# A change to a kernel

A Trainium2 kernel in raw Bass. Each change is traced through the code before it is run; then its result is given, and at the end why.

## The inputs

From the reference program:

~~~python
kernel_name = 'mk_macaron_d1_jaxref_r8_69cd41'
~~~

The reference program's inputs, by name, type and shape:

~~~text
L0_attn_hidden: float32 [8, 512, 128]
L0_attn_W_ctrl: float32 [128, 864]
L0_attn_b_ctrl: float32 [864]
L0_attn_W_block: float32 [64, 2, 2]
L0_attn_qconv_w: float32 [128, 4]
L0_attn_kconv_w: float32 [128, 4]
L0_attn_vconv_w: float32 [128, 4]
L0_attn_rms_m_w: float32 [8]
L0_attn_rms_v_w: float32 [128]
L0_attn_W_out: float32 [256, 128]
L0_attn_b_out: float32 [128]
L0_ffn_router_w: float32 [8, 128]
L0_ffn_gate_w: float32 [8, 512, 128]
L0_ffn_up_w: float32 [8, 512, 128]
L0_ffn_down_w: float32 [8, 128, 512]
~~~

## The kernel

This version passes the check below. Parts that the changes do not touch are left out, as marked.

~~~python
from contextlib import ExitStack
import numpy as np
import concourse.bass as bass
from concourse import mybir
P = 128
B, S, D = 8, 512, 128
H, HD, KT = 16, 8, 4
E, I = 8, 512
# ... lines 9 to 15 stand in the diff
    [0, D, D // 2, D, D, D, D, H, H, D]).tolist()
PAIR_ROWS = 5
HEAD_ROWS = 3 * HD + 2
FIRST = PAIR_ROWS * NPAIR + D
SECOND = HEAD_ROWS * H
# ... lines 21 to 26 left out
L_WB = L_BANG + 1
L_RMSV = L_WB + 4
L_RMSM = L_RMSV + 2
L_BOG = L_RMSM + HD
# ... lines 31 to 37 stand in the diff
TWO_PI_LO = TWO_PI - TWO_PI_HI
ROUND = 1.5 * 2 ** 23
PI_DOWN = 3.1415925
VEC_DOWN = 2.0 ** -20
VEC_CUT = 1e23
VEC_OVER = 2.0 ** 128 * VEC_DOWN ** 2
SCORE_FLOOR = -87.0
# ... lines 45 to 54 stand in the diff
RING_ROUTER2 = RING_ATT + NB * BLOCK_USES
def over(ap, axis, n):
    a = ap.unsqueeze(axis)
    shape = list(a.shape)
    shape[axis] = n
    return a.broadcast_to(shape)
class Chain:
    def __init__(self, eng, sem):
        self.eng, self.sem, self.base, self.k, self.saved = eng, sem, 0, 0, []
    def link(self, ins):
        ins.then_inc(self.sem, 1)
        self.k += 1
        self.eng.wait_ge(self.sem, self.base + self.k)
    def enter(self, i, per):
        self.saved.append((self.base, self.k))
        self.base, self.k = self.base + self.k + i * per, 0
    def leave(self, rounds, per):
        assert self.k == per, (self.k, per)
        self.base, k = self.saved.pop()
        self.k = k + rounds * per
def macaron_kernel(nc, hidden, w_ctrl, lane_consts, w_mem, w_vec, router_wt, gate_wt, up_wt, down_wt, out):
    ctx = ExitStack()
    with ctx:
        def sb(name, shape):
            return ctx.enter_context(nc.sbuf_tensor(name, shape, F32))
        def sem(name):
            return ctx.enter_context(nc.semaphore(name))
        X = sb("X", [P, TILES, D])
        gate_w = sb("gate_w", [P, E, I])
        up_w = sb("up_w", [P, E, I])
        down_w = sb("down_w", [P, E, CH, D])
        ctrl_w = sb("ctrl_w", [P, C_END])
        mem_w = sb("mem_w", [P, HD, 2 * D])
        vec_w = sb("vec_w", [P, 2, 2 * D])
        rout_w = sb("rout_w", [P, E])
# ... lines 90 to 102 stand in the diff
        qkv = region[:, 0:3 * HD * P].rearrange("p (s i t) -> p s i t", s=3, i=HD)
        reads = region[:, 0:HD * P].rearrange("p (t j) -> p t j", j=HD)
        memT = region[:, HD * P:2 * HD * P].rearrange("p (j t) -> p j t", j=HD)
        X0 = 3 * HD * P
        prod_q = region[:, X0:X0 + RD * 64].rearrange("p (t i j) -> p t i j", i=HD, j=HD)
# ... lines 108 to 114 stand in the diff
        qn = raw_f[:, 0:P * HD].rearrange("p (t i) -> p t i", i=HD)
        kb = raw_f[:, P * HD:2 * P * HD].rearrange("p (t i) -> p t i", i=HD)
        tail = sb("tail", [P, 3, HD, KT - 1])
        kx = sb("kx", [P, P, HD + 1])
# ... lines 119 to 123 left out
        upd = sb("upd", [P, 2, BB, P])
        xc = upd[:, :, :, :].rearrange("p c b t -> p (c b t)").rearrange("p (b d) -> p b d", d=D)
# ... lines 126 to 139 left out
        vec_sq = scr[:, :].rearrange("p (c t) -> p c t", t=P)
        rv = sb("rv", [P, B])
        vec_ss = sb("vec_ss", [P, B])
# ... lines 143 to 151 stand in the diff
        dve_step, pool_step = sem("dve_step"), sem("pool_step")
# ... lines 153 to 164 stand in the diff
            sem(n) for n in ("lanes_ready", "ang_reduced", "sincos_ready", "conv_ready", "conv_act",
                             "qk_squared", "qk_ssq", "qk_std"))
        rot_ready, vec_ready, vec_squared = sem("rot_ready"), sem("vec_ready"), sem("vec_squared")
        reads_ready, reads_squared, reads_ssq, reads_std, mem_ready = (
# ... lines 169 to 193 stand in the diff
                return turn[:, u % 2, :]
            def ln_turns(u, layer):
                pe.wait_ge(xn_ready, layer + 1)
                for half in range(2):
                    pe.wait_ge(turn_free, u[0] + half + 1)
                    for b in range(4):
                        last = pe.transpose(turn[:, (u[1] + half) % 2, b * P:(b + 1) * P],
                                            xc[:, 4 * half + b, :], ident)
                    last.then_inc(turned, 1)
            def router(u0, layer0, phase):
                with pe.Fori(0, NB) as n:
                    ln_turns((u0 + 4 * n, u0), layer0 + n)
                    pe.wait_ge(xnT_ready, 2 * (layer0 + n + 1))
                    for half in range(2):
                        pe.wait_ge(turn_free, u0 + 4 * n + 2 + half + 1)
                        for b in range(4):
                            t0 = (4 * half + b) * P
                            last = pe.matmul(turn[:, (u0 + half) % 2, b * E:(b + 1) * E],
                                             xnT_cur[:, t0:t0 + P], rout_w[:, :], start=True, stop=True)
# ... lines 213 to 248 stand in the diff
                    U = RING_ATT + n * BLOCK_USES
                    ln_turns((U, RING_ATT), NB + n)
                    pe.wait_ge(xnT_ready, 2 * (NB + n + 1))
                    s = RING_ATT + 2
                    for b in range(B):
                        for half in range(2):
                            pe.wait_ge(turn_free, U + 2 + 2 * b + half + 1)
                            c0, width = ((0, FIRST), (FIRST, SECOND))[half]
                            pe.matmul(turn[:, (s + half) % 2, 0:width], xnT_cur[:, b * P:(b + 1) * P],
                                      ctrl_w[:, c0:c0 + width], start=True, stop=True).then_inc(turned, 1)
                    pe.wait_ge(ctrl_ready, 2 * B * (n + 1))
                    u = 2 + 2 * B
                    def lane_group(u, cols):
                        pe.wait_ge(turn_free, U + u + 1)
                        for k, col in enumerate(cols):
                            last = pe.transpose(turn[0:P, (RING_ATT + u) % 2, k * P:(k + 1) * P], col, ident)
                        last.then_inc(turned, 1)
# ... lines 266 to 281 left out
                    for half in range(2):
                        pe.wait_ge(turn_free, U + u + 1)
                        for k in range(2):
                            for c in range(2):
                                last = pe.matmul(turn[:, (RING_ATT + u) % 2, 2 * k:2 * k + 2],
                                                 vec_sq[:, c * BB + 2 * half + k, :],
                                                 lc[:, L_PAIR:L_PAIR + 2], start=(c == 0), stop=(c == 1))
                        last.then_inc(turned, 1)
                        u += 1
                    pe.wait_ge(mem_ready, n + 1)
                    for bp in range(BB):
                        pe.wait_ge(turn_free, U + u + 1)
# ... lines 294 to 298 left out
                        for c in range(2):
                            last = pe.matmul(turn[:, bk, 2 * D:4 * D], vec_cut[:, c * BB + bp, :],
                                             vec_w[:, c, :], start=(c == 0), stop=(c == 1))
                        last.then_inc(turned, 1)
# ... lines 303 to 312 left out
        def _(act):
            def ln_part(layer, n8):
                act.wait_ge(centered, layer + 1)
                act.activation(sq, xc, ACT.Square).then_inc(squared, 1)
                act.wait_ge(var_ready, layer + 1)
                act.activation(stats[:, 1, :], stats[:, 0, :], ACT.Sqrt, bias=eps_ln,
                               scale=1.0 / D).then_inc(std_ready, 1)
            def router(u0, layer0, phase):
                with act.Fori(0, NB) as n:
# ... lines 322 to 329 stand in the diff
                        act.sem_inc(turn_free, 1)
                    for half in range(2):
                        act.wait_ge(turned, u0 + 4 * n + 2 + half + 1)
                        act.activation(router_tmp[:, 0, ds(n * B + half * 4, 4), :],
                                       turn[:, (u0 + half) % 2, 0:4 * E].rearrange("p (b e) -> p b e", e=E),
# ... lines 335 to 349 stand in the diff
                    ln_part(NB + n, None)
                    for half in range(2):
                        act.wait_ge(turned, U + half + 1)
                        act.activation(xnT_cur[:, half * 4 * P:(half + 1) * 4 * P],
                                       turn[:, (RING_ATT + half) % 2, :], ACT.Copy).then_inc(xnT_ready, 1)
                        act.wait_ge(xnT_ready, 2 * (NB + n) + half + 1)
                        act.sem_inc(turn_free, 1)
                    act.wait_ge(att_free, n + 1)
                    for b in range(B):
                        for half in range(2):
                            act.wait_ge(turned, U + 2 + 2 * b + half + 1)
                            src = turn[:, (RING_ATT + half) % 2, :]
                            if half == 0:
                                act.activation(pair_rows[:, :, b, :], src[:, 0:FIRST - D].rearrange(
                                    "p (r m) -> p r m", m=NPAIR), ACT.Copy)
                                last = act.activation(gate[:, b, :], src[:, FIRST - D:FIRST], ACT.Copy)
                            else:
                                last = act.activation(head_rows[:, :, b, :], src[:, 0:SECOND].rearrange(
                                    "p (r h) -> p r h", h=H), ACT.Copy)
                            last.then_inc(ctrl_ready, 1)
                            act.wait_ge(ctrl_ready, 2 * (B * n + b) + half + 1)
                            act.sem_inc(turn_free, 1)
                    u = 2 + 2 * B
                    def src(u, k0, k1):
                        return turn[:, (RING_ATT + u) % 2, k0 * P:k1 * P]
                    for part3 in range(3):
                        for i0 in (0, 4):
                            act.wait_ge(turned, U + u + 1)
                            for i in range(4):
                                col = L_BQKV + part3 * HD + i0 + i
                                last = act.activation(raw[:, part3, i0 + i, KT - 1:], src(u, i, i + 1), ACT.Identity,
                                                      bias=lc[:, col:col + 1])
                            last.then_inc(turn_free, 1)
# ... lines 383 to 415 left out
                    for half in range(2):
                        act.wait_ge(turned, U + u + 1)
                        act.activation(vec_ss[:, 4 * half:4 * half + 4], src(u, 0, 4)[:, 0:4], ACT.Copy)
                        act.activation(rv[:, 4 * half:4 * half + 4], src(u, 0, 4)[:, 0:4], ACT.Sqrt, bias=eps_vec,
                                       scale=1.0 / D).then_inc(vstd_ready, 1)
                        act.wait_ge(vstd_ready, 2 * n + half + 1)
                        act.sem_inc(turn_free, 1)
# ... lines 423 to 429 left out
                    for bp in range(BB):
                        act.wait_ge(turned, U + u + 1)
                        act.activation(ym[:, 2 * bp:2 * bp + 2, :],
                                       src(u, 0, 2).rearrange("p (b d) -> p b d", d=D), ACT.Copy)
                        for b2 in range(2):
                            last = act.activation(yv[:, 2 * bp + b2, :], src(u, 2 + b2, 3 + b2), ACT.Copy,
                                                  scale=rv[:, 2 * bp + b2:2 * bp + b2 + 1])
                        last.then_inc(y_ready, 1)
                        act.wait_ge(y_ready, BB * n + bp + 1)
                        act.sem_inc(turn_free, 1)
# ... lines 440 to 446 left out
            router(RING_ROUTER2, 2 * NB, 1)
            experts(1)
        @block.vector
# ... lines 450 to 458 stand in the diff
                dve.wait_ge(std_ready, layer + 1)
                link(dve.reciprocal(stats[:, 3, :], stats[:, 1, :]))
                dve.tensor_tensor(xc, xc, over(stats[:, 3, :], 2, D), ALU.mult).then_inc(xn_ready, 1)
            def router(u0, layer0, phase):
# ... lines 463 to 474 stand in the diff
                link(dve.tensor_reduce(top, lg, AX.X, ALU.max))
                link(dve.tensor_tensor(z, lg, per_tile(top), ALU.subtract))
                dve.tensor_scalar(z, z, SCORE_FLOOR, None, ALU.max).then_inc(shifted, 1)
                dve.wait_ge(shifted, phase + 1)
                def pick(m, scores):
                    link(dve.tensor_reduce(top, scores, AX.X, ALU.max))
                    link(dve.tensor_tensor(m, scores, per_tile(top), ALU.is_equal))
                    link(dve.tensor_tensor(m, m, over(order[:, :], 1, TILES), ALU.mult))
                    link(dve.tensor_reduce(top, m, AX.X, ALU.max))
                    link(dve.tensor_tensor(m, m, per_tile(top), ALU.is_equal))
# ... lines 485 to 529 stand in the diff
                dve.wait_ge(ctrl_ready, 2 * B * (n + 1))
                dve.tensor_tensor(gate[:, :, :], gate[:, :, :], over(lc[:, L_BOG:L_BOG + D], 1, B),
                                  ALU.add).then_inc(og_biased, 1)
                link(dve.tensor_copy(raw[:, :, :, 0:KT - 1], tail[:, :, :, :]))
                u = 2 + 2 * B + 6
                dve.wait_ge(turn_free, U + u + RING_CREDIT)
                for j in range(KT):
                    for s in range(3):
                        for i in range(HD):
                            col = L_CONV + (s * HD + i) * KT + j
                            w = lc[:, col:col + 1]
                            src = raw[:, s, i, j:j + P]
                            dst = qkv[:, s, i, :]
                            if j == 0:
                                if s == 0 and i == 0:
                                    dve.wait_ge(turned, U + 2 + 2 * B + 12)
                                last = dve.tensor_scalar(dst, src, w, None, ALU.mult)
                            else:
                                last = dve.scalar_tensor_tensor(dst, src, w, dst, ALU.mult, ALU.add)
                    if j < KT - 1:
                        link(last)
                    else:
                        last.then_inc(conv_ready, 1)
                link(dve.tensor_copy(tail[:, :, :, :], raw[:, :, :, P:P + KT - 1]))
                dve.wait_ge(turn_free, U + 2 + 2 * B + 12 + RING_CREDIT)
# ... lines 555 to 560 left out
                dve.tensor_scalar(cos_a[:, :], cos_a[:, :], np.pi / 2, None, ALU.add).then_inc(ang_reduced, 1)
                dve.wait_ge(qk_squared, n + 1)
                dve.tensor_reduce(norms[:, :, :], qk_sq.rearrange("p s i t -> p s t i"), AX.X,
                                  ALU.add).then_inc(qk_ssq, 1)
# ... lines 565 to 575 left out
                for c in range(2):
# ... lines 577 to 582 left out
                    u0, u1 = (upd[:, k].rearrange("p b t -> p (b t)") for k in range(2))
                    dve.scalar_tensor_tensor(r0, part[:, 0, :], -1.0, u0, ALU.mult, ALU.mult)
                    last = dve.tensor_tensor(r1, part[:, 1, :], u1, ALU.mult)
# ... lines 586 to 589 left out
                for half in range(P // HT):
# ... lines 591 to 593 left out
                    per = 4
# ... lines 595 to 617 left out
                dve.sem_inc(reads_ready, 1)
                dve.wait_ge(reads_squared, n + 1)
                dve.tensor_reduce(norms[:, 0, :], reads_sq, AX.X, ALU.add).then_inc(reads_ssq, 1)
                dve.wait_ge(reads_std, n + 1)
                link(dve.reciprocal(norms[:, 0, :], norms[:, 0, :]))
                dve.tensor_tensor(memT.rearrange("p j t -> p t j"), reads, over(norms[:, 0, :], 2, HD),
                                  ALU.mult).then_inc(mem_ready, 1)
# ... lines 625 to 627 left out
                dve.tensor_tensor(rv[:, :], rv[:, :], vec_ss[:, :], ALU.mult).then_inc(rv_ready, 1)
# ... lines 629 to 635 left out
                dve.sem_inc(att_free, 1)
# ... lines 637 to 641 left out
            dve.memset(tail[:, :, :, :], 0.0)
            dve.memset(states[:, 0, 0:HD, :], 0.0)
            dve.memset(kx[:, :, HD], 1.0)
# ... lines 645 to 654 stand in the diff
            for j in range(HD):
                dve.tensor_scalar(mem_w[:, j, :], mem_w[:, j, :], lc[:, L_RMSM + j:L_RMSM + j + 1], None, ALU.mult)
            for c in range(2):
                last = dve.tensor_scalar(vec_w[:, c, :], vec_w[:, c, :], lc[:, L_RMSV + c:L_RMSV + c + 1], None,
                                         ALU.mult)
            link(last)
            dve.sem_inc(att_free, 1)
# ... lines 662 to 668 left out
            experts(1)
        @block.gpsimd
        def _(pool):
# ... lines 672 to 677 stand in the diff
                pool.wait_ge(att_free, n + 1)
                pool.nop(nofuse=True)
                chain.enter(n, PER)
                link(pool.tensor_copy(vec[:, 0, :], vec[:, P, :]))
                pool.nop(nofuse=True)
                with pool.Fori(0, P) as t:
# ... lines 684 to 689 left out
                    c_t = cand[:, :, :, ds(t, 1)].rearrange("p c b t -> p c (b t)")
                    link(pool.tensor_tensor(nxt, vsum[:, :, :], c_t, ALU.add))
                chain.leave(P, 3)
# ... lines 693 to 698 stand in the diff
    lanes_bh = lambda a: np.tile(a, (B, 1))
    lanes_bp = lambda a: np.tile(a, (2, 1))
    q = bc[C_Q:C_A].reshape(3, H, HD).transpose(1, 0, 2).reshape(H, 3 * HD)
# ... lines 702 to 708 left out
    lc[:, L_WB:L_RMSV] = lanes_bp(x["L0_attn_W_block"].reshape(NPAIR, 4))
    lc[:, L_RMSV:L_RMSM] = lanes_bp(x["L0_attn_rms_v_w"].reshape(NPAIR, 2))
    lc[:, L_RMSM:L_BOG] = x["L0_attn_rms_m_w"]
# ... lines 712 to 718 stand in the diff
    by_head = lambda c0: c0 + np.arange(D).reshape(H, HD).T.ravel()
    return np.concatenate([by_pair(C_UG), np.arange(C_ANG, C_CAND), by_pair(C_CAND), np.arange(C_OG, C_END),
                           by_head(C_Q), by_head(C_K), by_head(C_V), np.arange(C_A, C_OG)])
# ... lines 722 to 751 left out
~~~

## The check

Each version is built for the chip and then run in the instruction-level simulator with its race detector on. The run must end, and the outputs must be finite and agree with the reference within bounds. A version can fail by a data race, a semaphore race, a deadlock, NaN or inf, wrong values, a read of memory that it has not written, or a refusal by the build. The simulator fills memory that was never written with NaN and refuses most reads of bytes that still belong to an earlier tile.

## Change 1, to the kernel above

~~~diff
--- before.py
+++ after.py
@@ -9,7 +9,13 @@
 CH = I // P
 NB = S // P
 TILES = NB * B
-G = TILES // 4
+TOP_K = 2
+TOK = TILES * P
+SLOT_TILES = TOK * TOP_K // P + E
+R = 8
+GATHER_LOOPS = SLOT_TILES // R
+ADD_TILES = R // TOP_K
+ADD_LOOPS = TILES // ADD_TILES
 NPAIR = D // 2
 BB = B // 2
 C_UG, C_ANG, C_CAND, C_Q, C_K, C_V, C_A, C_BE, C_OG, C_END = np.cumsum(
@@ -31,7 +37,10 @@
 L_BOUT = L_BOG + D
 L_ID = L_BOUT + D
 L_PAIR = L_ID + P
-L_END = L_PAIR + 2
+L_IOTA = L_PAIR + 2
+L_TOK = L_IOTA + P
+L_TRI = L_TOK + TILES
+L_END = L_TRI + P
 LN_EPS, RMS_EPS, NORM_EPS = 1e-5, 1e-6, 1e-12
 TWO_PI = 2 * np.pi
 TWO_PI_HI = 6.28125
@@ -45,10 +54,15 @@
 ALU = mybir.AluOpType
 ACT = mybir.ActivationFunctionType
 F32 = mybir.dt.float32
+U32 = mybir.dt.uint32
+I32 = mybir.dt.int32
 AX = mybir.AxisListType
 ds = bass.ds
-RING_CREDIT, H_CREDIT, DOWN_CREDIT, ACC_CREDIT, COPY_CREDIT = 2, 2, 4, 2, 1
-ROUTER_USES = 4 * NB + 1
+RING_CREDIT = 2
+ROWS_CREDIT = R
+X_CREDIT, UP_CREDIT, SILU_CREDIT, H_CREDIT, TURN_CREDIT, HT_CREDIT, DOWN_CREDIT, EO_CREDIT = 1, 2, 2, 2, 2, 2, 2, 1
+STORES = 4
+ROUTER_USES = 4 * NB + 3
 BLOCK_USES = 2 + 16 + 12 + 2 + 4
 RING_ROUTER1 = 0
 RING_ATT = ROUTER_USES
@@ -90,13 +104,24 @@
         lc = sb("lc", [P, L_END])
         ident = lc[:, L_ID:L_ID + P]
         ones = sb("ones", [P, P])
-        xnT_all = sb("xnT_all", [P, TILES * P])
         xnT_cur = sb("xnT_cur", [P, B * P])
         stats = sb("stats", [P, 4, B])
-        tok_w = sb("tok_w", [P, TILES, E])
+        tok_w = sb("tok_w", [P, TOP_K, TILES])
+        place = sb("place", [P, 3, TOP_K, TILES])
+        base_tile = sb("base_tile", [P, 4, E])
+        onehot = sb("onehot", [P, 4, P + SLOT_TILES])
+        slot_of = ctx.enter_context(nc.sbuf_tensor("slot_of", [P, TOP_K, TILES], U32))
+        token_of = ctx.enter_context(nc.sbuf_tensor("token_of", [P, SLOT_TILES], U32))
+        ids_now = ctx.enter_context(nc.sbuf_tensor("ids_now", [P, R], U32))
+        expert_f = sb("expert_f", [P, SLOT_TILES])
+        expert_of = ctx.enter_context(nc.sbuf_tensor("expert_of", [P, SLOT_TILES], I32))
         sums = sb("sums", [P, 4, 2 * E])
-        silu = sb("silu", [P, 2, 4 * P])
-        hT = sb("hT", [P, 4, 4 * P])
+        rows = sb("rows", [P, R, D])
+        xsT = sb("xsT", [P, 2, P])
+        silu = sb("silu", [P, 2, I])
+        hid = sb("hid", [P, 2, I])
+        hT = sb("hT", [P, 2, I])
+        eo = sb("eo", [P, STORES, D])
         region = sb("region", [P, B * C_OG])
         pair_rows = region[:, 0:PAIR_ROWS * B * NPAIR].rearrange("p (r b m) -> p r b m", b=B, m=NPAIR)
         head_rows = region[:, PAIR_ROWS * B * NPAIR:].rearrange("p (r b h) -> p r b h", b=B, h=H)
@@ -108,7 +133,7 @@
         reads_sq = region[:, X0:X0 + HD * P].rearrange("p (t j) -> p t j", j=HD)
         ym = region[:, X0:X0 + B * D].rearrange("p (b d) -> p b d", d=D)
         yv = region[:, X0 + B * D - 0:X0 + 2 * B * D].rearrange("p (b d) -> p b d", d=D)
-        router_tmp = region[:, 0:10 * TILES * E].rearrange("p (k m e) -> p k m e", k=10, e=E)
+        router_tmp = region[:, 0:16 * TILES * E].rearrange("p (k m e) -> p k m e", k=16, e=E)
         gate = sb("gate", [P, B, D])
         raw_f = sb("raw_f", [P, 3 * HD * (P + KT - 1)])
         raw = raw_f[:, :].rearrange("p (s i t) -> p s i t", s=3, i=HD)
@@ -143,9 +168,10 @@
         vec_cut = sb("vec_cut", [P, 2 * BB, P])
         epsv = sb("epsv", [P, 4])
         order = sb("order", [P, E])
-        gate_ps = ctx.enter_context(nc.psum_tensor("gate_ps", [P, 2, 4 * P], F32))
-        up_ps = ctx.enter_context(nc.psum_tensor("up_ps", [P, 2, 4 * P], F32))
-        eo_ps = ctx.enter_context(nc.psum_tensor("eo_ps", [P, 2, 4, D], F32))
+        gate_ps = ctx.enter_context(nc.psum_tensor("gate_ps", [P, 2, I], F32))
+        up_ps = ctx.enter_context(nc.psum_tensor("up_ps", [P, 2, I], F32))
+        xt_ps = ctx.enter_context(nc.psum_tensor("xt_ps", [P, 4 * P], F32))
+        eo_ps = ctx.enter_context(nc.psum_tensor("eo_ps", [P, 4 * P], F32))
         turn = ctx.enter_context(nc.psum_tensor("turn", [P, 2, 4 * P], F32))
         x_in, c_in, w_in, e_in, x_out = sem("x_in"), sem("c_in"), sem("w_in"), sem("e_in"), sem("x_out")
         consts_ready = sem("consts_ready")
@@ -153,12 +179,20 @@
         centered, squared, var_ready, std_ready, xn_ready = (
             sem(n) for n in ("centered", "squared", "var_ready", "std_ready", "xn_ready"))
         turned, turn_free = sem("turned"), sem("turn_free")
-        xnT_ready, xnT_copied = sem("xnT_ready"), sem("xnT_copied")
+        xnT_ready = sem("xnT_ready")
         logits_ready, shifted, exps_ready, colsums_ready, tokw_ready = (
             sem(n) for n in ("logits_ready", "shifted", "exps_ready", "colsums_ready", "tokw_ready"))
         sums_seen = sem("sums_seen")
-        gate_ready, up_ready, silu_ready, h_ready, down_done, acc_done, group_done = (
-            sem(n) for n in ("gate_ready", "up_ready", "silu_ready", "h_ready", "down_done", "acc_done", "group_done"))
+        masks_ready, prefix_ready, onehot_ready, onehot_used, token_of_ready, slots_ready = (
+            sem(n) for n in ("masks_ready", "prefix_ready", "onehot_ready", "onehot_used", "token_of_ready",
+                             "slots_ready"))
+        x_turned, xsT_ready, gate_ready, up_ready, silu_ready, h_ready, h_turned, hT_ready, down_done, eo_ready = (
+            sem(n) for n in ("x_turned", "xsT_ready", "gate_ready", "up_ready", "silu_ready", "h_ready", "h_turned",
+                             "hT_ready", "down_done", "eo_ready"))
+        xn_stored = sem("xn_stored")
+        rows_in = [sem(f"rows_in{k}") for k in range(R)]
+        eo_stored = [sem(f"eo_stored{k}") for k in range(STORES)]
+        rows_added, group_done = sem("rows_added"), sem("group_done")
         att_free, ctrl_ready, og_biased, gate_sig = (
             sem(n) for n in ("att_free", "ctrl_ready", "og_biased", "gate_sig"))
         lanes_ready, ang_reduced, sincos_ready, conv_ready, conv_act, qk_squared, qk_ssq, qk_std = (
@@ -169,25 +203,40 @@
             sem(n) for n in ("reads_ready", "reads_squared", "reads_ssq", "reads_std", "mem_ready"))
         vstd_ready, rv_ready, y_ready = sem("vstd_ready"), sem("rv_ready"), sem("y_ready")
         block = ctx.enter_context(nc.Block())
-        hid = hidden.rearrange("b (n t) d -> t n b d", t=P)
+        xn_dram = nc.dram_tensor("xn_dram", [TOK, D], F32).ap()
+        eo_dram = nc.dram_tensor("eo_dram", [SLOT_TILES * P, D], F32).ap()
+        x_src = hidden.rearrange("b (n t) d -> t n b d", t=P)
         res = out.rearrange("b (n t) d -> t n b d", t=P)
         @block.sync
         def _(sp):
             sp.dma_start(lc[:, :], lane_consts).then_inc(c_in, 16)
             sp.dma_start(rout_w[:, :], router_wt).then_inc(c_in, 16)
             for n in range(NB):
-                sp.dma_start(X[:, n * B:(n + 1) * B, :], hid[:, n]).then_inc(x_in, 16)
+                sp.dma_start(X[:, n * B:(n + 1) * B, :], x_src[:, n]).then_inc(x_in, 16)
             sp.dma_start(gate_w[:, :, :], gate_wt).then_inc(e_in, 16)
             sp.dma_start(up_w[:, :, :], up_wt).then_inc(e_in, 16)
             sp.dma_start(down_w[:, :, :, :], down_wt).then_inc(e_in, 16)
             sp.dma_start(ctrl_w[:, :], w_ctrl).then_inc(w_in, 16)
             sp.dma_start(mem_w[:, :, :], w_mem).then_inc(w_in, 16)
             sp.dma_start(vec_w[:, :, :], w_vec).then_inc(w_in, 16)
-            for g in range(G):
-                sp.wait_ge(group_done, G + g + 1)
-                b0 = 4 * (g % 2)
-                sp.dma_start(res[:, g // 2, b0:b0 + 4], X[:, 4 * g:4 * g + 4, :]).then_inc(x_out, 16)
-            sp.wait_ge(x_out, 16 * G)
+            def experts(phase):
+                for n in range(NB):
+                    sp.wait_ge(xn_ready, 2 * NB * phase + n + 1)
+                    sp.dma_start(xn_dram[n * B * P:(n + 1) * B * P, :].rearrange("(b t) d -> t b d", t=P),
+                                 xc).then_inc(xn_stored, 16)
+                with sp.Fori(0, GATHER_LOOPS) as i:
+                    for k in range(R):
+                        sp.wait_ge(eo_ready, phase * SLOT_TILES + i * R + k + 1 + EO_CREDIT)
+                        sp.dma_start(eo_dram[ds(i * (R * P) + k * P, P), :],
+                                     eo[:, k % STORES, :]).then_inc(eo_stored[k % STORES], 16)
+            experts(0)
+            experts(1)
+            for g in range(ADD_LOOPS):
+                sp.wait_ge(group_done, ADD_LOOPS + g + 1)
+                n, b0 = g * ADD_TILES // B, g * ADD_TILES % B
+                sp.dma_start(res[:, n, b0:b0 + ADD_TILES],
+                             X[:, g * ADD_TILES:(g + 1) * ADD_TILES, :]).then_inc(x_out, 16)
+            sp.wait_ge(x_out, 16 * ADD_LOOPS)
         @block.tensor
         def _(pe):
             def bank(u):
@@ -213,36 +262,81 @@
                         last.then_inc(turned, 1)
                 u = u0 + 4 * NB
                 pe.wait_ge(turn_free, u + 1)
+                pe.wait_ge(masks_ready, phase + 1)
+                masks = router_tmp[:, 5].rearrange("p m e -> p (m e)")
+                pe.matmul(turn[:, u % 2, 0:TILES * E], lc[:, L_TRI:L_TRI + P], masks, start=True, stop=True)
+                pe.matmul(turn[:, u % 2, TILES * E:2 * TILES * E], ones[:, :], masks,
+                          start=True, stop=True).then_inc(turned, 1)
+                u += 1
+                pe.wait_ge(turn_free, u + 1)
                 pe.wait_ge(colsums_ready, phase + 1)
                 pe.matmul(turn[:, u % 2, 0:2 * E], ones[:, :], sums[:, 0, :],
                           start=True, stop=True).then_inc(turned, 1)
+                u += 1
+                pe.wait_ge(turn_free, u + 1)
+                def tokens(i, start=False, stop=False):
+                    for k in range(4):
+                        pe.wait_ge(onehot_ready, phase * TOP_K * TILES + i * 4 + k + 1)
+                        pe.matmul(turn[:, u % 2, 0:SLOT_TILES], onehot[:, k, 0:P], onehot[:, k, P:],
+                                  start=start and k == 0, stop=stop and k == 3,
+                                  skip_group_check=True).then_inc(onehot_used, 1)
+                loops = TOP_K * TILES // 4
+                tokens(0, start=True)
+                with pe.Fori(1, loops - 1) as i:
+                    tokens(i)
+                tokens(loops - 1, stop=True)
+                pe.wait_ge(onehot_used, (phase + 1) * TOP_K * TILES + 4)
+                pe.sem_inc(turned, 1)
             def experts(phase):
+                j0 = phase * SLOT_TILES
                 pe.wait_ge(e_in, 48)
-                pe.wait_ge(xnT_copied, NB * (phase + 1) + COPY_CREDIT)
-                with pe.Fori(0, G) as g:
-                    toks = xnT_all[:, ds(g * 4 * P, 4 * P)]
-                    q0 = (phase * G + g) * E * CH
-                    k0 = (phase * G + g) * E
-                    def down(q):
-                        e, c = q // CH, q % CH
-                        pe.wait_ge(h_ready, q0 + q + 1 + H_CREDIT)
-                        if c == 0:
-                            pe.wait_ge(acc_done, k0 + e + 1)
-                        for t in range(4):
-                            last = pe.matmul(eo_ps[:, e % 2, t, :], hT[:, q % 4, t * P:(t + 1) * P],
-                                             down_w[:, e, c, :], start=(c == 0 and t == 0),
-                                             stop=(c == CH - 1), skip_group_check=True)
-                        last.then_inc(down_done, 1)
-                    for q in range(E * CH):
-                        e, c = q // CH, q % CH
-                        pe.wait_ge(h_ready, q0 + q + 1)
-                        pe.matmul(gate_ps[:, q % 2, :], gate_w[:, e, c * P:(c + 1) * P], toks,
-                                  start=True, stop=True).then_inc(gate_ready, 1)
-                        pe.matmul(up_ps[:, q % 2, :], up_w[:, e, c * P:(c + 1) * P], toks,
-                                  start=True, stop=True).then_inc(up_ready, 1)
-                        if q:
-                            down(q - 1)
-                    down(E * CH - 1)
+                pe.wait_ge(slots_ready, phase + 1)
+                pe.wait_ge(turn_free, phase * (RING_ROUTER2 - RING_ROUTER1) + ROUTER_USES + RING_CREDIT)
+                def turn_rows(i, k):
+                    pe.wait_ge(rows_in[k % R], 16 * (phase * (GATHER_LOOPS + ADD_LOOPS) + i + k // R + 1))
+                    pe.wait_ge(xsT_ready, j0 + i * R + k + X_CREDIT)
+                    pe.transpose(xt_ps[:, 0:P], rows[:, k % R, :], ident).then_inc(x_turned, 1)
+                def gate_up(i, k):
+                    e = pe.value_load(expert_of[0:1, ds(i * R + k, 1)], min_val=0, max_val=E - 1)
+                    pe.wait_ge(xsT_ready, j0 + i * R + k + 1 + X_CREDIT)
+                    pe.wait_ge(silu_ready, j0 + i * R + k + 1)
+                    pe.matmul(gate_ps[:, k % 2, :], xsT[:, k % 2, :],
+                              gate_w[:, ds(e, 1), :].rearrange("p a i -> p (a i)"),
+                              start=True, stop=True).then_inc(gate_ready, 1)
+                    pe.wait_ge(h_ready, j0 + i * R + k + 1)
+                    pe.matmul(up_ps[:, k % 2, :], xsT[:, k % 2, :],
+                              up_w[:, ds(e, 1), :].rearrange("p a i -> p (a i)"),
+                              start=True, stop=True).then_inc(up_ready, 1)
+                def turn_hidden(i, k):
+                    pe.wait_ge(h_ready, j0 + i * R + k + 1 + H_CREDIT)
+                    pe.wait_ge(hT_ready, j0 + i * R + k + 1)
+                    for c in range(CH):
+                        last = pe.transpose(turn[:, k % 2, c * P:(c + 1) * P], hid[:, k % 2, c * P:(c + 1) * P], ident)
+                    last.then_inc(h_turned, 1)
+                def down(i, k):
+                    e = pe.value_load(expert_of[0:1, ds(i * R + k, 1)], min_val=0, max_val=E - 1)
+                    pe.wait_ge(hT_ready, j0 + i * R + k + 1 + HT_CREDIT)
+                    pe.wait_ge(eo_ready, j0 + i * R + k + EO_CREDIT)
+                    for c in range(CH):
+                        last = pe.matmul(eo_ps[:, 0:D], hT[:, k % 2, c * P:(c + 1) * P],
+                                         down_w[:, ds(e, 1), c, :].rearrange("p a d -> p (a d)"),
+                                         start=(c == 0), stop=(c == CH - 1))
+                    last.then_inc(down_done, 1)
+                turn_rows(0, 0)
+                turn_rows(0, 1)
+                gate_up(0, 0)
+                def body(i, last=False):
+                    for k in range(R):
+                        if not last or k + 2 < R:
+                            turn_rows(i, k + 2)
+                        if not last or k + 1 < R:
+                            gate_up(i, k + 1)
+                        turn_hidden(i, k)
+                        down(i, k)
+                with pe.Fori(0, GATHER_LOOPS - 1) as i:
+                    body(i)
+                body(GATHER_LOOPS - 1, last=True)
+                pe.wait_ge(hT_ready, j0 + SLOT_TILES + HT_CREDIT)
             def attention():
                 pe.wait_ge(w_in, 48)
                 with pe.Fori(0, NB) as n:
@@ -322,8 +416,6 @@
                     ln_part(layer0 + n, None)
                     for half in range(2):
                         act.wait_ge(turned, u0 + 4 * n + half + 1)
-                        if half == 0:
-                            act.wait_ge(xnT_copied, phase * NB + n + 1)
                         act.activation(xnT_cur[:, half * 4 * P:(half + 1) * 4 * P],
                                        turn[:, (u0 + half) % 2, :], ACT.Copy).then_inc(xnT_ready, 1)
                         act.wait_ge(xnT_ready, 2 * (layer0 + n) + half + 1)
@@ -335,15 +427,35 @@
                                        ACT.Copy).then_inc(turn_free, 1)
                 act.wait_ge(shifted, phase + 1)
                 act.activation(router_tmp[:, 2], router_tmp[:, 1], ACT.Exp).then_inc(exps_ready, 1)
-                act.wait_ge(turned, u0 + 4 * NB + 1)
-                act.activation(sums[:, 1, :], turn[:, (u0 + 4 * NB) % 2, 0:2 * E], ACT.Copy).then_inc(turn_free, 1)
+                u = u0 + 4 * NB
+                act.wait_ge(turned, u + 1)
+                act.activation(router_tmp[:, 8:10].rearrange("p k m e -> p (k m e)"), turn[:, u % 2, :],
+                               ACT.Copy).then_inc(turn_free, 1)
+                act.wait_ge(turned, u + 2)
+                act.activation(sums[:, 1, :], turn[:, (u + 1) % 2, 0:2 * E], ACT.Copy).then_inc(turn_free, 1)
+                act.wait_ge(turned, u + 3)
+                act.activation(token_of[:, :], turn[:, u % 2, 0:SLOT_TILES], ACT.Copy).then_inc(token_of_ready, 1)
+                act.wait_ge(token_of_ready, phase + 1)
+                act.sem_inc(turn_free, 1)
             def experts(phase):
-                with act.Fori(0, G) as g:
-                    q0 = (phase * G + g) * E * CH
-                    for q in range(E * CH):
-                        act.wait_ge(gate_ready, q0 + q + 1)
-                        act.wait_ge(h_ready, q0 + q + 1)
-                        act.activation(silu[:, q % 2, :], gate_ps[:, q % 2, :], ACT.Silu).then_inc(silu_ready, 1)
+                j0 = phase * SLOT_TILES
+                def gate_silu(i, k):
+                    act.wait_ge(gate_ready, j0 + i * R + k + 1)
+                    act.wait_ge(h_ready, j0 + i * R + k + 1)
+                    act.activation(silu[:, k % 2, :], gate_ps[:, k % 2, :], ACT.Silu).then_inc(silu_ready, 1)
+                def copy_hidden(i, k):
+                    act.wait_ge(h_turned, j0 + i * R + k + 1 + TURN_CREDIT)
+                    act.wait_ge(down_done, j0 + i * R + k + 1)
+                    act.activation(hT[:, k % 2, :], turn[:, k % 2, :], ACT.Copy).then_inc(hT_ready, 1)
+                def body(i, last=False):
+                    for k in range(R):
+                        if not last or k + 1 < R:
+                            gate_silu(i, k + 1)
+                        copy_hidden(i, k)
+                gate_silu(0, 0)
+                with act.Fori(0, GATHER_LOOPS - 1) as i:
+                    body(i)
+                body(GATHER_LOOPS - 1, last=True)
             def attention():
                 with act.Fori(0, NB) as n:
                     U = RING_ATT + n * BLOCK_USES
@@ -450,9 +562,11 @@
         def _(dve):
             chain = Chain(dve, dve_step)
             link = chain.link
-            def layernorm(layer, x_block):
+            def layernorm(layer, x_block, stored=None):
                 link(dve.tensor_reduce(stats[:, 0, :], x_block, AX.X, ALU.add))
                 link(dve.tensor_scalar(stats[:, 2, :], stats[:, 0, :], 1.0 / D, None, ALU.mult))
+                if stored is not None:
+                    dve.wait_ge(xn_stored, 16 * (stored + 1))
                 dve.tensor_tensor(xc, x_block, over(stats[:, 2, :], 2, D), ALU.subtract).then_inc(centered, 1)
                 dve.wait_ge(squared, layer + 1)
                 dve.tensor_reduce(stats[:, 0, :], sq, AX.X, ALU.add).then_inc(var_ready, 1)
@@ -463,12 +577,11 @@
                 chain_per = 3
                 with dve.Fori(0, NB) as n:
                     chain.enter(n, chain_per)
-                    layernorm(layer0 + n, X[:, ds(n * B, B), :])
+                    layernorm(layer0 + n, X[:, ds(n * B, B), :], stored=phase * NB + n)
                     dve.wait_ge(xnT_ready, 2 * (layer0 + n + 1))
-                    dve.tensor_copy(xnT_all[:, ds(n * B * P, B * P)], xnT_cur[:, :]).then_inc(xnT_copied, 1)
                 chain.leave(NB, chain_per)
                 dve.wait_ge(turn_free, u0 + 4 * NB + RING_CREDIT)
-                lg, z, ex, m1, m2, rank, z2, w = (router_tmp[:, k] for k in range(8))
+                lg, z, ex, m1, m2, both, z2, w, before, whole, pos, ping, tmp = (router_tmp[:, k] for k in range(13))
                 top = sums[:, 2:4, :].rearrange("p a e -> p (a e)")
                 def per_tile(a):
                     return over(a, 2, E)
@@ -485,45 +598,109 @@
                 pick(m1, z)
                 link(dve.scalar_tensor_tensor(z2, m1, -1e4, z, ALU.mult, ALU.add))
                 pick(m2, z2)
-                link(dve.tensor_tensor(m1, m1, m2, ALU.add))
+                dve.tensor_tensor(both, m1, m2, ALU.add).then_inc(masks_ready, 1)
+                dve.wait_ge(masks_ready, phase + 1)
                 dve.wait_ge(exps_ready, phase + 1)
-                link(dve.tensor_tensor(w, m1, ex, ALU.mult))
+                link(dve.tensor_tensor(w, both, ex, ALU.mult))
                 link(dve.tensor_reduce(top, w, AX.X, ALU.add))
                 link(dve.reciprocal(top, top))
                 link(dve.tensor_tensor(w, w, per_tile(top), ALU.mult))
                 link(dve.tensor_reduce(sums[:, 0, 0:E], w.rearrange("p m e -> p e m"), AX.X, ALU.add))
-                dve.tensor_reduce(sums[:, 0, E:2 * E], m1.rearrange("p m e -> p e m"), AX.X,
+                dve.tensor_reduce(sums[:, 0, E:2 * E], both.rearrange("p m e -> p e m"), AX.X,
                                   ALU.add).then_inc(colsums_ready, 1)
-                dve.wait_ge(turn_free, u0 + ROUTER_USES + RING_CREDIT)
+                dve.wait_ge(turn_free, u0 + 4 * NB + 1 + RING_CREDIT)
+                link(dve.tensor_tensor(pos, before, whole, ALU.subtract))
+                src, dst = whole, ping
+                step = 1
+                while step < TILES:
+                    dve.tensor_copy(dst[:, 0:step, :], src[:, 0:step, :])
+                    link(dve.tensor_tensor(dst[:, step:, :], src[:, step:, :], src[:, 0:TILES - step, :], ALU.add))
+                    src, dst = dst, (tmp if dst is ping else ping)
+                    step *= 2
+                link(dve.tensor_tensor(pos, pos, src, ALU.add))
+                dve.wait_ge(turn_free, u0 + 4 * NB + 2 + RING_CREDIT)
                 cnt, tot = sums[:, 1, E:2 * E], sums[:, 1, 0:E]
+                need, first, acc, _ = (base_tile[:, k, :] for k in range(4))
+                link(dve.tensor_scalar(need, cnt, P / 2 - 0.5, 1.0 / P, ALU.add, ALU.mult))
+                link(dve.tensor_scalar(need, need, ROUND, None, ALU.add))
+                link(dve.tensor_scalar(need, need, ROUND, None, ALU.subtract))
+                link(dve.memset(first, 0.0))
+                for e in range(1, E):
+                    link(dve.tensor_tensor(first[:, e:e + 1], first[:, e - 1:e], need[:, e - 1:e], ALU.add))
+                link(dve.tensor_scalar(acc, first, float(P), None, ALU.mult))
+                link(dve.tensor_tensor(pos, pos, over(acc, 1, TILES), ALU.add))
                 link(dve.tensor_scalar(cnt, cnt, 1.0, None, ALU.max))
                 link(dve.reciprocal(cnt, cnt))
                 link(dve.scalar_tensor_tensor(tot, tot, 0.5, cnt, ALU.mult, ALU.mult))
-                link(dve.tensor_tensor(tok_w[:, :, :], m1, over(tot, 1, TILES), ALU.mult))
+                for k, m in enumerate((m1, m2)):
+                    link(dve.tensor_tensor(tmp, m, pos, ALU.mult))
+                    link(dve.tensor_reduce(place[:, 0, k, :], tmp, AX.X, ALU.add))
+                    link(dve.tensor_tensor(tmp, m, over(tot, 1, TILES), ALU.mult))
+                    link(dve.tensor_reduce(tok_w[:, k, :], tmp, AX.X, ALU.add))
+                num, tile, row = (place[:, k] for k in range(3))
+                link(dve.tensor_scalar(tile, num, P / 2 - 0.5, 1.0 / P, ALU.subtract, ALU.mult))
+                link(dve.tensor_scalar(tile, tile, ROUND, None, ALU.add))
+                link(dve.tensor_scalar(tile, tile, ROUND, None, ALU.subtract))
+                link(dve.scalar_tensor_tensor(row, tile, -float(P), num, ALU.mult, ALU.add))
+                dve.tensor_copy(slot_of[:, :, :], num)
+                tiles = lc[:, L_IOTA:L_IOTA + SLOT_TILES]
+                link(dve.tensor_scalar(expert_f[:, :], tiles, first[:, 1:2], None, ALU.is_ge))
+                for e in range(2, E):
+                    link(dve.scalar_tensor_tensor(expert_f[:, :], tiles, first[:, e:e + 1], expert_f[:, :],
+                                                  ALU.is_ge, ALU.add))
+                dve.tensor_copy(expert_of[:, :], expert_f[:, :]).then_inc(slots_ready, 1)
+                with dve.Fori(0, TILES // 2) as i:
+                    for k in range(4):
+                        m, c = i * 2 + k // TOP_K, k % TOP_K
+                        dve.wait_ge(onehot_used, phase * TOP_K * TILES + i * 4 + k + 1)
+                        dve.tensor_scalar(onehot[:, k, 0:P], lc[:, L_IOTA:L_IOTA + P], row[:, c, ds(m, 1)], None,
+                                          ALU.is_equal)
+                        dve.tensor_scalar(onehot[:, k, P:], tiles, tile[:, c, ds(m, 1)],
+                                          lc[:, ds(m + L_TOK, 1)], ALU.is_equal, ALU.mult).then_inc(onehot_ready, 1)
             def experts(phase):
-                with dve.Fori(0, G) as g:
-                    q0 = (phase * G + g) * E * CH
-                    k0 = (phase * G + g) * E
-                    for q in range(E * CH):
-                        e, c = q // CH, q % CH
-                        dve.wait_ge(silu_ready, q0 + q + 1)
-                        dve.wait_ge(up_ready, q0 + q + 1)
-                        dve.wait_ge(down_done, q0 + q + 1)
-                        dve.tensor_tensor(hT[:, q % 4, :], silu[:, q % 2, :], up_ps[:, q % 2, :],
-                                          ALU.mult).then_inc(h_ready, 1)
-                        if c == 1 and e > 0:
-                            accumulate(g, k0, q0, e - 1)
-                    accumulate(g, k0, q0, E - 1)
-                    dve.wait_ge(acc_done, k0 + E + ACC_CREDIT)
+                j0 = phase * SLOT_TILES
+                def copy_rows(i, k):
+                    dve.wait_ge(x_turned, j0 + i * R + k + 1 + ROWS_CREDIT)
+                    dve.wait_ge(up_ready, j0 + i * R + k + 1)
+                    dve.tensor_copy(xsT[:, k % 2, :], xt_ps[:, 0:P]).then_inc(xsT_ready, 1)
+                def hidden_product(i, k):
+                    dve.wait_ge(silu_ready, j0 + i * R + k + 1 + SILU_CREDIT)
+                    dve.wait_ge(up_ready, j0 + i * R + k + 1 + UP_CREDIT)
+                    dve.wait_ge(h_turned, j0 + i * R + k + 1)
+                    dve.tensor_tensor(hid[:, k % 2, :], silu[:, k % 2, :], up_ps[:, k % 2, :],
+                                      ALU.mult).then_inc(h_ready, 1)
+                def copy_out(i, k):
+                    dve.wait_ge(down_done, j0 + i * R + k + 1 + DOWN_CREDIT)
+                    dve.wait_ge(eo_stored[k % STORES], 16 * ((j0 + i * R + k) // STORES + 1)
+                                if isinstance(i, int) else i * (16 * R // STORES) + 16 * ((j0 + k) // STORES + 1))
+                    dve.tensor_copy(eo[:, k % STORES, :], eo_ps[:, 0:D]).then_inc(eo_ready, 1)
+                def body(i, last=False):
+                    for k in range(R):
+                        if not last or k + 2 < R:
+                            copy_rows(i, k + 2)
+                        if not last or k + 1 < R:
+                            hidden_product(i, k + 1)
+                        copy_out(i, k)
+                copy_rows(0, 0)
+                copy_rows(0, 1)
+                hidden_product(0, 0)
+                with dve.Fori(0, GATHER_LOOPS - 1) as i:
+                    body(i)
+                body(GATHER_LOOPS - 1, last=True)
+                per = 2
+                with dve.Fori(0, ADD_LOOPS) as i:
+                    chain.enter(i, per)
+                    for k in range(R):
+                        c, t = k // ADD_TILES, k % ADD_TILES
+                        dve.wait_ge(rows_in[k], 16 * (phase * (GATHER_LOOPS + ADD_LOOPS) + GATHER_LOOPS + i + 1))
+                        x = X[:, ds(i * ADD_TILES + t, 1), :].rearrange("p a d -> p (a d)")
+                        last = dve.scalar_tensor_tensor(x, rows[:, k, :], tok_w[:, c, ds(i * ADD_TILES + t, 1)], x,
+                                                        ALU.mult, ALU.add)
+                        if t == ADD_TILES - 1:
+                            link(last)
+                            dve.sem_inc(rows_added, ADD_TILES)
                     dve.sem_inc(group_done, 1)
-            def accumulate(g, k0, q0, e):
-                dve.wait_ge(down_done, q0 + (e + 1) * CH + DOWN_CREDIT)
-                dve.wait_ge(acc_done, k0 + e + ACC_CREDIT)
-                for t in range(4):
-                    x = X[:, ds(g * 4 + t, 1), :].rearrange("p a d -> p (a d)")
-                    last = dve.scalar_tensor_tensor(x, eo_ps[:, e % 2, t, :],
-                                                    tok_w[:, ds(g * 4 + t, 1), e], x, ALU.mult, ALU.add)
-                last.then_inc(acc_done, 1)
+                chain.leave(ADD_LOOPS, per)
             def att_block(n):
                 U = RING_ATT + n * BLOCK_USES
                 layernorm(NB + n, X[:, ds(n * B, B), :])
@@ -645,10 +822,20 @@
             link(dve.memset(delta[:, :], 0.0))
             dve.sem_inc(consts_ready, 1)
             dve.sem_inc(turn_free, RING_CREDIT)
+            dve.sem_inc(x_turned, ROWS_CREDIT)
+            dve.sem_inc(rows_added, ROWS_CREDIT)
+            dve.sem_inc(xsT_ready, X_CREDIT)
+            dve.sem_inc(up_ready, UP_CREDIT)
+            dve.sem_inc(silu_ready, SILU_CREDIT)
             dve.sem_inc(h_ready, H_CREDIT)
+            dve.sem_inc(h_turned, TURN_CREDIT)
+            dve.sem_inc(hT_ready, HT_CREDIT)
             dve.sem_inc(down_done, DOWN_CREDIT)
-            dve.sem_inc(acc_done, ACC_CREDIT)
-            dve.sem_inc(xnT_copied, COPY_CREDIT)
+            dve.sem_inc(eo_ready, EO_CREDIT)
+            dve.sem_inc(onehot_used, 4)
+            dve.sem_inc(xn_stored, 16)
+            for k in range(STORES):
+                dve.sem_inc(eo_stored[k], 16)
             dve.wait_ge(x_in, 16 * NB)
             router(RING_ROUTER1, 0, 0)
             dve.wait_ge(w_in, 48)
@@ -672,6 +859,43 @@
             chain = Chain(pool, pool_step)
             link = chain.link
             link(pool.memset(vec[:, P, :], 0.0))
+            def gathers(phase):
+                loops0 = phase * (GATHER_LOOPS + ADD_LOOPS)
+                pool.wait_ge(token_of_ready, phase + 1)
+                pool.wait_ge(xn_stored, 16 * (NB * (phase + 1) + 1))
+                if phase:
+                    pool.wait_ge(rows_added, R * ADD_LOOPS * phase + ROWS_CREDIT)
+                def all_rows_in(i, first):
+                    for k in range(R):
+                        pool.wait_ge(rows_in[k], 16 * (loops0 + first + i))
+                        pool.nop(nofuse=True)
+                def fetch(i, first, table, src, free, free0):
+                    link(pool.tensor_copy(*table))
+                    pool.nop(nofuse=True)
+                    for k in range(R):
+                        pool.wait_ge(free, free0 + i * R + k + 1)
+                        pool.nop(nofuse=True)
+                        pool.indirect_dma_start(
+                            out=rows[:, k, :], out_offset=None, in_=src,
+                            in_offset=bass.IndirectOffsetOnAxis(ap=ids_now[:, k:k + 1], axis=0),
+                        ).then_inc(rows_in[k], 16)
+                fetch(0, 0, (ids_now[:, :], token_of[:, 0:R]), xn_dram, x_turned, phase * SLOT_TILES)
+                with pool.Fori(1, GATHER_LOOPS) as i:
+                    chain.enter(i - 1, 1)
+                    all_rows_in(i, 0)
+                    fetch(i, 0, (ids_now[:, :], token_of[:, ds(i * R, R)]), xn_dram, x_turned, phase * SLOT_TILES)
+                chain.leave(GATHER_LOOPS - 1, 1)
+                for k in range(STORES):
+                    pool.wait_ge(eo_stored[k], 16 * (SLOT_TILES // STORES * (phase + 1) + 1))
+                with pool.Fori(0, ADD_LOOPS) as i:
+                    chain.enter(i, 1)
+                    all_rows_in(i, GATHER_LOOPS)
+                    fetch(i, GATHER_LOOPS,
+                          (ids_now[:, :].rearrange("p (c t) -> p c t", c=TOP_K),
+                           slot_of[:, :, ds(i * ADD_TILES, ADD_TILES)]),
+                          eo_dram, rows_added, phase * R * ADD_LOOPS)
+                chain.leave(ADD_LOOPS, 1)
+            gathers(0)
             PER = 1 + 3 * P
             with pool.Fori(0, NB) as n:
                 pool.wait_ge(rot_ready, n + 1)
@@ -693,6 +917,7 @@
                 pool.tensor_scalar(vec_cut[:, :, :], vec[:, 1:P + 1, :].rearrange("p t c -> p c t"),
                                    VEC_CUT, -VEC_CUT, ALU.min, ALU.max).then_inc(vec_ready, 1)
             chain.leave(NB, PER)
+            gathers(1)
 def lane_constants(x):
     bc = x["L0_attn_b_ctrl"]
     lc = np.zeros((P, L_END), np.float32)
@@ -712,7 +937,10 @@
     lc[:, L_BOG:L_BOUT] = bc[C_OG:C_END]
     lc[:, L_BOUT:L_ID] = x["L0_attn_b_out"]
     lc[:, L_ID:L_PAIR] = np.eye(P, dtype=np.float32)
-    lc[:, L_PAIR:L_END] = np.repeat(np.eye(2, dtype=np.float32), NPAIR, axis=0)
+    lc[:, L_PAIR:L_IOTA] = np.repeat(np.eye(2, dtype=np.float32), NPAIR, axis=0)
+    lc[:, L_IOTA:L_TOK] = np.arange(P)
+    lc[:, L_TOK:L_TRI] = np.arange(TOK).reshape(TILES, P).T
+    lc[:, L_TRI:L_END] = np.triu(np.ones((P, P), np.float32), 1)
     return lc
 def control_columns():
     by_pair = lambda c0: c0 + np.arange(D).reshape(NPAIR, 2).T.ravel()
~~~

### Trace

1. Hunks in order.
- Constants: TOP_K=2, TOK=4096, SLOT_TILES=72, R=8, GATHER_LOOPS=9, ADD_TILES=4, ADD_LOOPS=8; `lc` gains iota, token and triangle columns.
- Credits change; ROUTER_USES goes from 17 to 19.
- Buffers: `xnT_all` goes; `place`, `onehot`, `slot_of`, `token_of`, `ids_now`, `expert_of`, `rows`, `xsT`, `hid`, `eo` arrive; `router_tmp` widens to 16.
- PSUM: `xt_ps` and a one-bank `eo_ps` replace the two-bank `eo_ps`.
- Semaphores for these; DRAM `xn_dram`, `eo_dram`.
- sync stores `xc` and `eo`, then the result.
- tensor: masks, token matmuls, per-tile expert pipeline.
- scalar: the `xnT_copied` wait goes; new copies.
- vector: slot placement, pipeline copies, final adds.
- gpsimd: indirect gathers.
- Host constants are filled.

2. Space. Removed: 16384 (`xnT_all`) + 4096 (`hT`) + 768 (`tok_w`) = 21248 bytes. Added: 4096+1024+4096+2048+768+128+3200+256+288+32+288+288+1152 = 17664. SBUF use falls. PSUM is gate 2 + up 2 + xt 1 + eo 1 + turn 2 = 8 banks, exactly the eight that the Trainium skill's PSUM page gives. `region` holds 8*736=5888 floats and `router_tmp` takes 4096, so it fits.

3. Removed `xnT_copied`. Can scalar overwrite `xnT_cur` while router matmuls of layer n read it? Scalar waits `turned, u0 + 4 * n + 2 + half + 1` for both halves before layer n+1, so those matmuls are complete. Vector's next write of `xc` follows `xnT_ready, 2 * (layer0 + n + 1)`, hence the transposes, and `xn_stored, 16 * (stored + 1)`: credit 16 plus n stores, hence the DMA read. In attention, `layernorm` has no such wait, but gpsimd needed `16 * (NB + 1)` before the gathers that vector consumed first.

4. Router turn ring, phase 0. Uses 16, 17, 18 are masks, column sums, tokens. Use 18 shares its bank with 16 and waits `turn_free` 19, that is 17 real frees, so use 16 is copied. Vector reads `before`/`whole` after 19 (16+1+2), and `sums` after 20. PE enters experts at 21 = 19+2; in phase 1 at 163+19+2=184, the total then. The two mask matmuls share a bank with start=True each, but in disjoint columns and without accumulation; the skill's PSUM page says start clears bits, not data.

5. Positions. `np.triu(...,1)` as stationary counts strictly earlier tokens. The scan over 32 tiles runs steps 1,2,4,8,16, alternating ping and tmp; source and destination never coincide. Only the second instruction of a step is linked: is the prefix copy visible? It precedes the linked one on vector, whose queue the skill calls strict FIFO, so the wait on the linked one covers it. `pos` = before − whole + inclusive sum is right. ceil: cnt=1 gives 64.5/128 to 1, 128 gives 191.5/128 to 1, 0 gives 0. Tiles sum to at most 71. Slot 127: 63.5/128 rounds to 0; slot 128: 64.5/128 rounds to 1.

6. Token matmuls. Vector writes 64 one-hots; at j it waits `onehot_used` j+1 with credit 4, so j−4 has been consumed. PE runs 4+14*4+4=64 with one start. Unfilled slots read token 0, a valid row. `L_TOK` column m holds m*128+p, matching the layout of `xn_dram`. Scalar converts whole numbers to U32. Does vector read `lc` before it has landed? Its wait on `turn_free` follows PE transposes that use `ident`; PE's own wait for `c_in` is among lines left out.

7. Gathers. `fetch(0…)` copies ids, links, then waits `x_turned`: credit 8 lets loop 0 through. Loop i≥1 waits 16*(loops0+i) on every `rows_in`, so `ids_now` is not replaced under a DMA and one DMA per semaphore is in flight. Element j needs j−7 real transposes, so row j−8 is out. PE waits 16*(i+k//R+1). Add loops: rows are reused at i=0 on `rows_added` credit alone; is the last transpose done? `eo_stored[k] >= 16*(18*(phase+1)+1)` means all 72 outputs are in DRAM, which implies it. Phase 1 waits `rows_added` 64+8. Chain: `enter(i - 1, 1)`, one link, `leave(8, 1)`; then `(8, 1)`. Counts agree.

8. Pipeline at tile j.
- `turn_rows` waits xsT j+1: j real copies, so `xt_ps` is free.
- `copy_rows` waits `up_ready` j+1, credit 2: up j−2 done, `xsT` slot free, and gate j−2 precedes it on PE.
- `gate_ps` waits silu j−2; `up_ps` and `silu` wait product j−2; `hid` waits turn j−2; `turn` waits copy j−2; `hT` waits down j−2; `eo_ps` waits copy j−1.
- `eo` slot waits 16*(j//4+1): j=0 takes the credit; j=4 needs one store; j0=72 gives 18 more per slot; a loop adds 32.

R is even, so k%2 keeps parity. All banks are reused safely.

9. Deadlock. PE turn(j+2), gate_up(j+1), turn_hidden(j), down(j). Vector's `copy_rows(j+2)` needs up j, issued before turn(j+2). gate_up(j+1) needs product j−1, from an earlier vector round. Product j+1 needs up j+1 and turn_hidden j−1: both available. Scalar's silu j+1 precedes copy j, and down(j) needs copy j. j=0: `copy_rows(0,1)` needs `up_ready` 2, the credit. Last body drops k+2 and k+1 past 8. No cycle.

10. Operands. xsT [D, tokens] against `gate_w[:, ds(e, 1), :]` gives [tokens, 512], one bank. hid chunks transpose to [I, tokens]; `down` accumulates four chunks into [tokens, D]. gpsimd touches only SBUF and DRAM. `value_load` reads `expert_of` after `slots_ready`. There are 64 such loads in all; whether the registers suffice, no printed line shows.

11. Final adds. c=0 updates four X tiles, links, then c=1 updates the same tiles: ordered; two links per loop match `per = 2`. sync waits `ADD_LOOPS + g + 1`, and `res[:, n, b0:b0+4]` matches X tiles 4g to 4g+3. `tmp` overlaps `ym` in `region`, but those vector reads precede it. `tok_w` holds each chosen expert's averaged weight, as before.

12. Weighing. No fault was traced. The riskiest access is the reuse of `rows` by the add gathers, closed by `pool.wait_ge(eo_stored[k], 16 * (SLOT_TILES // STORES * (phase + 1) + 1))`. What remains is a build refusal over registers, unsupported by the lines. The forecast is a pass.

Verdict before the run: it passes the check (chance of passing: 77 in 100).

### Result

The version passed the check.

## Why change 1 passed

A near version failed with a data race:

~~~text
RaceCondition: Single-core race (core 0)
WRITE(upd) without proper synchronization with prior op READ(upd) which is PE instruction #1, but this WRITE is only synchronized with PE instructions through #0.
Prior Instruction I-292 :  PE Matmult wait:S[turn_free]>=R[PE_tmp_289] out=[dt.float32@turn_set:[[1024, 128], [1, 128]]] in=[dt.float32@lc_set+397:[[815, 128], [1, 128]], dt.float32@upd_set:[[1024, 128], [1, 128]]] start_tensor_calc=True stop_tensor_calc=True is_transpose=True tile_size=(128, 128) tile_position=(0, 0) 
[cut]
~~~

From that version to this one:

~~~diff
--- before.py
+++ after.py
@@ -579,4 +579,5 @@
                     chain.enter(n, chain_per)
                     layernorm(layer0 + n, X[:, ds(n * B, B), :], stored=phase * NB + n)
+                    dve.wait_ge(xnT_ready, 2 * (layer0 + n + 1))
                 chain.leave(NB, chain_per)
                 dve.wait_ge(turn_free, u0 + 4 * NB + RING_CREDIT)
~~~

The easiest thing to break was the reuse of `xc`, a view of `upd`. In each router trip `layernorm` writes `xc`, the sync queue stores it to `xn_dram`, and PE transposes it into `turn`. The next trip's subtract overwrites it.

The new `dve.wait_ge(xn_stored, 16 * (stored + 1))` orders that overwrite only after the DMA store. Ordering against PE comes from `dve.wait_ge(xnT_ready, 2 * (layer0 + n + 1))`. Scalar raises `xnT_ready` on each copy out of `turn` into `xnT_cur`. Each copy waits on `turned`, which PE raises on the last transpose of a half. Two increments per layer therefore mean that all eight transposes have read `xc`.

The change removed the `xnT_all` copy behind this wait, so the wait now seems to guard nothing. It stood in the earlier kernel too and protected `xc` there.

The near version lacks exactly this line. Its message reports WRITE(upd) unordered with a PE read: a `Matmult` with `is_transpose=True`, reading `upd_set` and `lc_set+397`, which is `ident`. The write is likely the next trip's subtract; the message does not name that instruction.

The deciding rule comes from the code and the message, and the Trainium skill's overview agrees: engines run independently and synchronize only through semaphores. The near version on a chip: not run.

The trace in hindsight. The forecast was right. Step 3 decided it: it names "`xnT_ready, 2 * (layer0 + n + 1)`, hence the transposes" beside the `xn_stored` wait for the DMA read, which are the two orders that `xc` needs. The near version shows the second wait cannot replace the first.

Recounted: 21248 bytes removed, 17664 added, 184 for `turn_free`, 71 tiles at most, 64 `value_load` calls. Step 12 ranked the reuse of `rows` as riskiest; the run that failed was over `xc`.

Step 6 left the PE wait on `c_in` to omitted lines, and step 10 left register supply open. The pass settles both for the build and the simulator only.

To carry over. When a change removes the instruction behind a wait, list every buffer that the wait also releases before treating it as spare; here a DMA-store wait on `xc` did not cover the PE transposes that read the same bytes.
